# A change to a kernel

A Trainium2 kernel in raw Bass for eight cores. Each change is traced through the code before it is run; then its result is given, and at the end why.

## The inputs

From the reference program:

~~~python
kernel_name = 'mk_recurrent_d1_jaxref_1024_2796e7'
def setup_inputs(seed: int = 0):
    np.random.seed(seed)
    _w = jnp.asarray
    def _L0_attn_setup():
        import jax, jax.numpy as jnp
        import numpy as np
        PALACE_N = 64
        PALACE_BLOCK = 8
        def _palace_base():
            pid = jnp.arange(PALACE_N) // PALACE_BLOCK
            intra = pid[:, None] == pid[None, :]
            return jnp.where(intra, 1.0, 0.5).astype(jnp.float32)
        def _get_mask(T, inter_palace_weight):
            base = _palace_base()
            ii = jnp.arange(T) % PALACE_N
            base_T = base[ii[:, None], ii[None, :]]
            intra = (base_T == 1.0).astype(jnp.float32)
            inter = (base_T < 1.0).astype(jnp.float32)
            return intra + jax.nn.sigmoid(inter_palace_weight) * inter
        key = jax.random.key(seed)
        ks = jax.random.split(key, 5)
        B, T, D = (4, 2048, 1024)
        x = jax.random.normal(ks[0], (B, T, D), dtype=jnp.float32)
        s = 1.0 / np.sqrt(D)
        Wq = jax.random.normal(ks[1], (D, D), dtype=jnp.float32) * s
        Wk = jax.random.normal(ks[2], (D, D), dtype=jnp.float32) * s
        Wv = jax.random.normal(ks[3], (D, D), dtype=jnp.float32) * s
        inter_palace_weight = jnp.float32(0.1)
        return {'x': x, 'Wq': Wq, 'Wk': Wk, 'Wv': Wv, 'inter_palace_weight': inter_palace_weight}
    _L0_attn_in = _L0_attn_setup()
    def _L0_ffn_setup():
        import jax, jax.numpy as jnp
        import numpy as np
        EPS = 1e-05
        def _quantize(W):
            gamma = jnp.mean(jnp.abs(W))
            return jnp.clip(jnp.round(W / (gamma + EPS)), -1.0, 1.0)
        key = jax.random.key(seed)
        k_x, k_w1, k_b1, k_w2, k_b2 = jax.random.split(key, 5)
        n_embd = 1024
        d_ff = 4 * n_embd
        B, S = (4, 4096)
        bound1 = 1.0 / np.sqrt(n_embd)
        bound2 = 1.0 / np.sqrt(d_ff)
        x = jax.random.normal(k_x, (B, S, n_embd), dtype=jnp.float32)
        W1 = jax.random.uniform(k_w1, (d_ff, n_embd), jnp.float32, -bound1, bound1)
        b1 = jax.random.uniform(k_b1, (d_ff,), jnp.float32, -bound1, bound1)
        W2 = jax.random.uniform(k_w2, (n_embd, d_ff), jnp.float32, -bound2, bound2)
        b2 = jax.random.uniform(k_b2, (n_embd,), jnp.float32, -bound2, bound2)
        return {'x': x, 'W1': W1, 'b1': b1, 'W2': W2, 'b2': b2}
    _L0_ffn_in = _L0_ffn_setup()
    _d = {
        "L0_attn_x": _L0_attn_in["x"],
        "L0_attn_Wq": _L0_attn_in["Wq"],
        "L0_attn_Wk": _L0_attn_in["Wk"],
        "L0_attn_Wv": _L0_attn_in["Wv"],
        "L0_attn_inter_palace_weight": _L0_attn_in["inter_palace_weight"],
        "L0_ffn_W1": _L0_ffn_in["W1"],
        "L0_ffn_b1": _L0_ffn_in["b1"],
        "L0_ffn_W2": _L0_ffn_in["W2"],
        "L0_ffn_b2": _L0_ffn_in["b2"],
    }
    _x0 = _d["L0_attn_x"]
    _d["L0_attn_x"] = jax.random.normal(jax.random.fold_in(jax.random.key(seed), 1), (8, 2048, 1024), dtype=_x0.dtype)
    del _x0
    return _d
~~~

## The kernel

This version passes the check below.

~~~python
import contextlib
import numpy as np
import concourse.bass as bass
import concourse.mybir as mybir
from concourse.bass_utils import run_bass_kernel_spmd
F32 = mybir.dt.float32
BF16 = mybir.dt.bfloat16
AF = mybir.ActivationFunctionType
ALU = mybir.AluOpType
AX = mybir.AxisListType
T, D, F = 2048, 1024, 4096
H, HD = 16, 64
HP = H // 2
DC = D // 128
KC = T // 128
TS = T // 512
NQ = 4
FCQ = F // NQ // 128
NITP = HP * TS
NGR = NITP * KC // 2
NGAM = F * D // (128 * 2048)
ARENA = 206816
XR = 4
PR = 4
QR = 4
SR = 3
GR = 3
ER = 8
PRE = [("K", 0, 0), ("Q", 0), ("K", 0, 1), ("K", 0, 2), ("K", 0, 3)]
FFN = []
for _q in range(NQ):
    FFN += [("F1", _q, fc, ts) for fc in range(FCQ) for ts in range(TS)]
    FFN += [("F2", _q, dc, ts) for dc in range(DC) for ts in range(TS)]
F_OF = {u: i for i, u in enumerate(FFN)}
THR_SLOT = (30, 58)
FFN_FROM = 32
def build_slots():
    slot = [None] * NGR
    for i in range(1, NITP):
        slot[8 * i - 3] = ("Q", i)
    for hp in range(1, HP):
        for ts, back in enumerate((16, 13, 10, 7)):
            slot[32 * hp - back] = ("K", hp, ts)
    for k in range(2):
        assert slot[THR_SLOT[k]] is None
        slot[THR_SLOT[k]] = ("THR", k)
    free = [g for g in range(NGR) if slot[g] is None]
    vs = [("V", tc) for tc in range(KC)]
    fs = list(FFN)
    for g in free:
        if vs:
            slot[g] = vs.pop(0)
        elif g >= FFN_FROM:
            slot[g] = fs.pop(0)
    return slot, fs
SLOT, TAIL = build_slots()
UNITS = PRE + [u for u in SLOT if u is not None] + TAIL
NPRE = len(PRE)
NATT = len(UNITS) - len(TAIL)
U_OF = {u: i for i, u in enumerate(UNITS)}
LASTF2 = [("F2", NQ - 1, dc, ts) for dc in range(DC) for ts in range(TS)]
BANK = [6 + i % 2 if i < NATT else (i - NATT) % 8 for i in range(len(UNITS))]
ON_ACT = {u for u in TAIL if u[0] == "F1"} | set(LASTF2)
EV_AT = {}
_n = [0, 0]
for _u in UNITS:
    _n[_u in ON_ACT] += 1
    EV_AT[_u] = _n[_u in ON_ACT]
GAM_AT = {}
for _i in range(NGAM):
    GAM_AT.setdefault(4 + (3 * _i) // 2, []).append(_i)
for _i in range(NGAM):
    GAM_AT.setdefault(29 + (7 * _i) // 4, []).append(NGAM + _i)
THR_EV = {THR_SLOT[0] + 1: 0, THR_SLOT[1] + 1: 1}
NQZ = len(FFN) // 4
def quant_after(f):
    return f // 4 + 2 if f % 4 == 1 and f // 4 + 2 < NQZ else None
STAGE = []
for _g in range(NGR + 1):
    STAGE += [("gam", i) for i in GAM_AT.get(_g, [])]
    if THR_EV.get(_g) == 0:
        STAGE += [("qz", 0), ("qz", 1)]
    if _g >= 1 and SLOT[_g - 1] in F_OF:
        if quant_after(F_OF[SLOT[_g - 1]]) is not None:
            STAGE.append(("qz", quant_after(F_OF[SLOT[_g - 1]])))
for _u in TAIL:
    if quant_after(F_OF[_u]) is not None:
        STAGE.append(("qz", quant_after(F_OF[_u])))
assert len(STAGE) == 2 * NGAM + NQZ
def perm_for(t):
    pid = (np.arange(t) % 64) // 8
    return np.argsort(pid, kind="stable")
def build_nc():
    nc = bass.Bass("TRN2", target_bir_lowering=False)
    xP = nc.dram_tensor("xP", [T, D], F32, kind="ExternalInput").ap()
    xT = nc.dram_tensor("xT", [D, T], F32, kind="ExternalInput").ap()
    wqd = nc.dram_tensor("wqb", [HP * 128, DC * 128], F32, kind="ExternalInput").ap()
    wkd = nc.dram_tensor("wkb", [HP * 128, DC * 128], F32, kind="ExternalInput").ap()
    wvd = nc.dram_tensor("wvb", [2 * 128, DC * 512], F32, kind="ExternalInput").ap()
    w1d = nc.dram_tensor("w1b", [F, D], F32, kind="ExternalInput").ap()
    w2d = nc.dram_tensor("w2b", [F, D], F32, kind="ExternalInput").ap()
    b1d = nc.dram_tensor("b1r", [128, F // 128], F32, kind="ExternalInput").ap()
    b2d = nc.dram_tensor("b2r", [128, DC], F32, kind="ExternalInput").ap()
    ipwd = nc.dram_tensor("ipw", [128, 1], F32, kind="ExternalInput").ap()
    idd = nc.dram_tensor("ident", [128, 128], BF16, kind="ExternalInput").ap()
    outT = nc.dram_tensor("outT", [D, T], F32, kind="ExternalOutput").ap()
    arena = nc.alloc_sbuf_tensor("arena", [128, ARENA], mybir.dt.uint8).ap()
    def at(off, cols, dtype):
        return arena[0:128, off:off + cols * (2 if dtype == BF16 else 4)].bitcast(dtype)
    vt = at(2 * T, HP * KC * 192, BF16)
    s_of = [at(0 if p == 0 else 2 * T + 2 * KC * 192 * (p - 1), T, BF16) for p in range(HP)]
    o = 2 * T + 2 * HP * KC * 192
    o_xn = o
    xn = at(o, DC * T, BF16)
    o += 2 * DC * T
    o_att = o
    qb = [at(o + 2048 * i, 1024, BF16) for i in range(2)]
    o += 4096
    kb = [at(o + 2 * T * i, T, BF16) for i in range(2)]
    o += 4 * T
    pt = [at(o + 2048 * i, 1024, BF16) for i in range(PR)]
    o += 2048 * PR
    wq = at(o, 1024, BF16)
    wk = at(o + 2048, 1024, BF16)
    o += 4096
    un = [at(o + 1024 * i, 512, BF16) for i in range(2)]
    lnd = at(o + 2048, 512, F32)
    rcp = at(o + 4096, 512, BF16)
    o += 5120
    xr = [at(o_xn + 2048 * i, 512, F32) for i in range(ER)]
    ot = [at(o_att + 2048 * i, 512, F32) for i in range(ER)]
    cb = at(o_att + 2048 * ER, 512, F32)
    gb = [at(o_att + 2048 * ER + 2048 + 1024 * i, 512, BF16) for i in range(2)]
    assert o_att + 2048 * ER + 4096 <= o
    o_y = o
    y = at(o, DC * T, BF16)
    o += 2 * DC * T
    o_h = o
    h = at(o, FCQ * T, BF16)
    o += 2 * FCQ * T
    gam = [at(o_y + 8192 * i, 2048, F32) for i in range(GR)]
    wv = [at(o_h + 20480, DC * 512, BF16), at(o_y + 8192 * GR, DC * 512, BF16)]
    xs = [at(o_h + 4096 * i, 1024, F32) for i in range(XR)]
    xh = [at(o_h + 16384 + 2048 * i, 1024, BF16) for i in range(2)]
    stg = [at(o + 4096 * i, 1024, F32) for i in range(SR)]
    o += 4096 * SR
    wz = [at(o + 2048 * i, 1024, BF16) for i in range(QR)]
    o += 2048 * QR
    lt = at(o, 1024, BF16)
    o += 2048
    ident = at(o, 128, BF16)
    o += 256
    b1r = at(o, F // 128, F32)
    o += 128
    b2r = at(o, DC, F32)
    o += 32
    gred = at(o, 2 * NGAM, F32)
    o += 128
    gsum = [at(o + 32 * i, 1, F32) for i in range(2)]
    thr = [at(o + 64 + 32 * i, 1, F32) for i in range(2)]
    thrn = [at(o + 128 + 32 * i, 1, F32) for i in range(2)]
    o += 192
    onesf = at(o, 128, F32)
    o += 512
    ipwt, sge, sgp, sig, epsT = [at(o + 32 * i, 1, F32) for i in range(5)]
    o += 160
    bst = [at(o + 64 * i, 12, F32) for i in range(2)]
    o += 128
    bmv = [at(o + 32 * i, 2, F32) for i in range(2)]
    lnv = [at(o + 64 + 32 * i, 1, F32) for i in range(2)]
    rsd = [at(o + 128 + 32 * i, 1, F32) for i in range(2)]
    o += 192
    biasm4 = at(o, 1, F32)
    o += 32
    assert o <= ARENA, o
    PS = nc.alloc_psum_tensor("PS", [128, 4096], F32).ap()
    PSh = PS.bitcast(BF16)
    def bank(i):
        return PS[:, 512 * i:512 * (i + 1)]
    def v_a(hp, kc):
        return vt[:, 192 * (hp * KC + kc):192 * (hp * KC + kc) + 128]
    def v_b(hp, kc):
        return vt[:, 192 * (hp * KC + kc) + 64:192 * (hp * KC + kc) + 192]
    def v_heads(half, kc):
        return vt.rearrange("p (h k a c) -> p h k a c", h=HP, k=KC, a=3)[:, 4 * half:4 * half + 4, kc, 0:3:2, :]
    es = contextlib.ExitStack()
    def sem(name):
        return es.enter_context(nc.semaphore(name))
    d_id, d_b1, d_b2, d_ipw = sem("d_id"), sem("d_b1"), sem("d_b2"), sem("d_ipw")
    d_x = [sem(f"d_x{i}") for i in range(XR)]
    d_wv = [sem(f"d_wv{i}") for i in range(2)]
    d_wq, d_wk = sem("d_wq"), sem("d_wk")
    d_gam = [sem(f"d_gam{i}") for i in range(GR)]
    d_stg = [sem(f"d_stg{i}") for i in range(SR)]
    d_xr = [sem(f"d_xr{i}") for i in range(ER)]
    d_out = [sem(f"d_out{i}") for i in range(ER)]
    p_tr, p_v, p_u, p_s, p_pv = sem("p_tr"), sem("p_v"), sem("p_u"), sem("p_s"), sem("p_pv")
    a_sg, a_lnv, a_rs, a_xn, a_v = sem("a_sg"), sem("a_lnv"), sem("a_rs"), sem("a_xn"), sem("a_v")
    a_exp, a_ln, a_rc, a_u = sem("a_exp"), sem("a_ln"), sem("a_rc"), sem("a_u")
    v_c, v_sg, v_st, v_mv, v_xh = sem("v_c"), sem("v_sg"), sem("v_st"), sem("v_mv"), sem("v_xh")
    v_u, v_n, v_s = sem("v_u"), sem("v_n"), sem("v_s")
    v_gam, v_gs, v_thr, v_lt, v_qz = sem("v_gam"), sem("v_gs"), sem("v_thr"), sem("v_lt"), sem("v_qz")
    v_cb, v_o = sem("v_cb"), sem("v_o")
    def wait_out_of_psum(e, units):
        on_v = [EV_AT[u] for u in units if u not in ON_ACT]
        on_a = [EV_AT[u] for u in units if u in ON_ACT]
        if on_v:
            e.wait_ge(v_u, max(on_v))
        if on_a:
            e.wait_ge(a_u, max(on_a))
    def sync_program(e):
        e.dma_start(out=xs[0][:], in_=xP[0:128, :]).then_inc(d_x[0], 16)
        e.dma_start(out=ident[:], in_=idd[:]).then_inc(d_id, 16)
        e.dma_start(out=ipwt[:], in_=ipwd[:]).then_inc(d_ipw, 16)
        e.dma_start(out=b1r[:], in_=b1d[:]).then_inc(d_b1, 16)
        e.dma_start(out=b2r[:], in_=b2d[:]).then_inc(d_b2, 16)
        for tc in range(1, KC):
            if tc >= XR:
                e.wait_ge(v_xh, tc - XR + 1)
            e.dma_start(out=xs[tc % XR][:], in_=xP[tc * 128:(tc + 1) * 128, :]).then_inc(d_x[tc % XR], 16)
        for kind, i in STAGE:
            if kind == "gam":
                src = (w1d if i < NGAM else w2d)[256 * (i % NGAM):256 * (i % NGAM + 1), :]
                if i >= GR:
                    e.wait_ge(v_gam, i - GR + 1)
                e.dma_start(out=gam[i % GR][:], in_=src.rearrange("(b p) n -> p b n", p=128)
                            ).then_inc(d_gam[i % GR], 16)
            else:
                qi, j = i // 16, i % 16
                row = (qi * 8 + j % 8) * 128
                if i >= SR:
                    e.wait_ge(v_qz, i - SR + 1)
                e.dma_start(out=stg[i % SR][:], in_=(w1d if j < 8 else w2d)[row:row + 128, :]
                            ).then_inc(d_stg[i % SR], 16)
    def gpsimd_program(e):
        e.dma_start(out=wv[0][:], in_=wvd[0:128, :]).then_inc(d_wv[0], 16)
        e.dma_start(out=wk[:], in_=wkd[0:128, :]).then_inc(d_wk, 16)
        e.dma_start(out=wq[:], in_=wqd[0:128, :]).then_inc(d_wq, 16)
        e.wait_ge(v_xh, KC - 4)
        e.dma_start(out=wv[1][:], in_=wvd[128:256, :]).then_inc(d_wv[1], 16)
        for hp in range(1, HP):
            e.wait_ge(p_u, U_OF[("K", hp - 1, TS - 1)] + 1)
            e.dma_start(out=wk[:], in_=wkd[hp * 128:(hp + 1) * 128, :]).then_inc(d_wk, 16)
            e.wait_ge(p_u, U_OF[("Q", hp * TS - 1)] + 1)
            e.dma_start(out=wq[:], in_=wqd[hp * 128:(hp + 1) * 128, :]).then_inc(d_wq, 16)
        e.wait_ge(v_s, NITP)
        e.wait_ge(p_u, U_OF[("F1", NQ - 1, FCQ - 1, TS - 1)] + 1)
        for i in range(len(LASTF2) + ER):
            if i >= ER:
                n = i - ER
                dc, ts = LASTF2[n][2], LASTF2[n][3]
                e.wait_ge(v_o, n + 1)
                e.dma_start(out=outT[dc * 128:(dc + 1) * 128, ts * 512:(ts + 1) * 512],
                            in_=ot[n % ER][:]).then_inc(d_out[n % ER], 16)
            if i < len(LASTF2):
                dc, ts = LASTF2[i][2], LASTF2[i][3]
                e.dma_start(out=xr[i % ER][:], in_=xT[dc * 128:(dc + 1) * 128, ts * 512:(ts + 1) * 512]
                            ).then_inc(d_xr[i % ER], 16)
        for i in range(ER):
            e.wait_ge(d_out[i], 16 * (len(LASTF2) // ER))
    def tensor_program(e):
        def unit(u):
            i = U_OF[u]
            out = bank(BANK[i])
            before = [j for j in range(i) if BANK[j] == BANK[i]]
            if before:
                wait_out_of_psum(e, [UNITS[before[-1]]])
            if u[0] == "K":
                hp, ts = u[1], u[2]
                if ts == 0:
                    e.wait_ge(d_wk, 16 * (hp + 1))
                for c in range(DC):
                    mm = e.matmul(out, wk[:, c * 128:(c + 1) * 128],
                                  xn[:, c * T + ts * 512:c * T + (ts + 1) * 512],
                                  start=(c == 0), stop=(c == DC - 1))
            elif u[0] == "Q":
                hp, ts = u[1] // TS, u[1] % TS
                if ts == 0:
                    e.wait_ge(d_wq, 16 * (hp + 1))
                for c in range(DC):
                    mm = e.matmul(out, wq[:, c * 128:(c + 1) * 128],
                                  xn[:, c * T + ts * 512:c * T + (ts + 1) * 512],
                                  start=(c == 0), stop=(c == DC - 1))
            elif u[0] == "V":
                tc = u[1]
                if tc == 0:
                    e.wait_ge(d_wv[1], 16)
                for c in range(DC):
                    mm = e.matmul(out, xn[:, c * T + tc * 128:c * T + (tc + 1) * 128],
                                  wv[1][:, c * 512:(c + 1) * 512],
                                  start=(c == 0), stop=(c == DC - 1))
            elif u[0] == "THR":
                e.wait_ge(v_gs, u[1] + 1)
                mm = e.matmul(out[:, 0:1], onesf[:], gsum[u[1]][:], start=True, stop=True)
            elif u[0] == "F1":
                n = F_OF[u] // 4
                ts = u[3]
                if ts == 0:
                    e.wait_ge(v_qz, n + 1)
                for c in range(DC):
                    mm = e.matmul(out, wz[n % QR][:, c * 128:(c + 1) * 128],
                                  xn[:, c * T + ts * 512:c * T + (ts + 1) * 512],
                                  start=(c == 0), stop=(c == DC - 1))
            else:
                n = F_OF[u] // 4
                qi, dc, ts = u[1], u[2], u[3]
                last = qi == NQ - 1
                if ts == 0:
                    e.wait_ge(v_qz, n + 1)
                if dc == 0:
                    wait_out_of_psum(e, [("F1", qi, fc, ts) for fc in range(FCQ)])
                if last:
                    wait_out_of_psum(e, [("F2", qi - 1, dc, ts)])
                    e.matmul(out, ident[:], y[:, dc * T + ts * 512:dc * T + (ts + 1) * 512],
                             start=True, stop=False)
                for c in range(FCQ):
                    mm = e.matmul(out, wz[n % QR][:, c * 128:(c + 1) * 128],
                                  h[:, c * T + ts * 512:c * T + (ts + 1) * 512],
                                  start=(c == 0 and not last), stop=(c == FCQ - 1))
            mm.then_inc(p_u, 1)
        def transposes(tc):
            e.wait_ge(v_xh, tc + 1)
            if tc >= 2:
                e.wait_ge(a_xn, tc - 1)
            for c in range(DC):
                mm = e.transpose(PSh[:, 1024 * (tc % 2) + 128 * c:1024 * (tc % 2) + 128 * (c + 1)],
                                 xh[tc % 2][:, c * 128:(c + 1) * 128], ident[:])
            mm.then_inc(p_tr, 1)
        def v_first(tc):
            e.wait_ge(a_xn, tc + 1)
            if tc >= 2:
                e.wait_ge(a_v, tc - 1)
            for c in range(DC):
                mm = e.matmul(bank(2 + tc % 2), xn[:, c * T + tc * 128:c * T + (tc + 1) * 128],
                              wv[0][:, c * 512:(c + 1) * 512], start=(c == 0), stop=(c == DC - 1))
            mm.then_inc(p_v, 1)
        e.wait_ge(d_id, 16)
        for tc in range(KC):
            transposes(tc)
            if tc == 1:
                e.wait_ge(d_wv[0], 16)
            if tc >= 1:
                v_first(tc - 1)
            if tc >= 4 and tc % 4 == 0:
                unit(("K", 0, tc // 4 - 1))
                if tc == 4:
                    unit(("Q", 0))
        v_first(KC - 1)
        unit(("K", 0, TS - 1))
        def scores(g):
            itp, j = g // 8, g % 8
            hp, qs = itp // TS, itp % TS
            if g == 0:
                e.wait_ge(a_xn, KC)
                e.wait_ge(a_v, KC)
            if j == 0:
                wait_out_of_psum(e, [("Q", itp)])
            if j % 2 == 0 and qs == 0:
                wait_out_of_psum(e, [("K", hp, j // 2)])
            q0, q1 = 256, 768
            step = None
            if j // 2 == qs:
                q0, step = (0, 512) if j % 2 == 0 else (256, 512)
            for kc in (2 * j, 2 * j + 1):
                gi = itp * KC + kc
                b = 2 * (kc % 2)
                if gi >= 2:
                    e.wait_ge(a_exp, gi - 1)
                for hh in range(2):
                    rows = slice(64 * hh, 64 * hh + 64)
                    if step is None:
                        rhs = qb[itp % 2][rows, q0:q1]
                    else:
                        rhs = qb[itp % 2].rearrange("p (b s c) -> p b s c", b=2, s=2)[rows, :, q0 // 256, :]
                    mm = e.matmul(bank(b + hh), kb[hp % 2][rows, kc * 128:(kc + 1) * 128], rhs,
                                  start=True, stop=True, tile_position=(64 * hh, 0))
                mm.then_inc(p_s, 1)
        def pv(g):
            itp, j = g // 8, g % 8
            hp = itp // TS
            if j == 0 and itp >= 1:
                e.wait_ge(v_n, 2 * itp)
                e.wait_ge(a_ln, 2 * itp)
            if g == HP // 2 * TS * 8:
                wait_out_of_psum(e, [("V", tc) for tc in range(KC)])
            for kc in (2 * j, 2 * j + 1):
                gi = itp * KC + kc
                e.wait_ge(a_exp, gi + 1)
                e.matmul(bank(4), v_a(hp, kc), pt[gi % PR][:, 0:512], start=(kc == 0), stop=(kc == KC - 1))
                e.matmul(bank(5), v_b(hp, kc), pt[gi % PR][:, 512:1024], start=(kc == 0),
                         stop=(kc == KC - 1)).then_inc(p_pv, 1)
        e.wait_ge(v_c, 4)
        for g in range(NGR):
            scores(g)
            if g >= 1:
                pv(g - 1)
            if SLOT[g] is not None:
                unit(SLOT[g])
        pv(NGR - 1)
        for n, u in enumerate(TAIL):
            if n == 0:
                e.wait_ge(a_exp, NITP * KC)
            if n == 4:
                e.wait_ge(v_n, 2 * NITP)
                e.wait_ge(a_ln, 2 * NITP)
            unit(u)
    def scalar_program(e):
        e.wait_ge(d_ipw, 16)
        e.activation(out=sge[:], in_=ipwt[:], func=AF.Exp, scale=-1.0).then_inc(a_sg, 1)
        def to_xn(tc):
            e.wait_ge(p_tr, tc + 1)
            e.activation(out=xn.rearrange("p (c t) -> p c t", c=DC)[:, :, tc * 128:(tc + 1) * 128],
                         in_=PSh[:, 1024 * (tc % 2):1024 * (tc % 2 + 1)].rearrange("p (c t) -> p c t", c=DC),
                         func=AF.Copy).then_inc(a_xn, 1)
        def to_vt(tc):
            e.wait_ge(p_v, tc + 1)
            e.activation(out=v_heads(0, tc), in_=bank(2 + tc % 2).rearrange("p (h a c) -> p h a c", h=4, a=2),
                         func=AF.Copy).then_inc(a_v, 1)
        e.wait_ge(v_c, 2)
        for tc in range(KC):
            e.wait_ge(v_mv, tc + 1)
            e.activation(out=lnv[tc % 2][:], in_=bmv[tc % 2][:, 1:2], func=AF.Ln,
                         bias=epsT[:, 0:1]).then_inc(a_lnv, 1)
            e.wait_ge(a_lnv, tc + 1)
            if tc >= 2:
                e.wait_ge(v_xh, tc - 1)
            e.activation(out=rsd[tc % 2][:], in_=lnv[tc % 2][:], func=AF.Exp, scale=-0.5).then_inc(a_rs, 1)
            if tc >= 1:
                to_xn(tc - 1)
            if tc >= 2:
                to_vt(tc - 2)
        to_xn(KC - 1)
        to_vt(KC - 2)
        to_vt(KC - 1)
        def exps(gi):
            b = 1024 * (gi % 2)
            e.wait_ge(p_s, gi + 1)
            if gi >= PR:
                e.wait_ge(p_pv, gi - PR + 1)
            e.activation(out=pt[gi % PR][:], in_=PS[:, b:b + 1024], func=AF.Exp,
                         scale=0.125, bias=biasm4[:, 0:1]).then_inc(a_exp, 1)
        def ln_den(itp):
            e.wait_ge(p_pv, (itp + 1) * KC)
            e.activation(out=lnd[0:64, :], in_=bank(4)[64:128, :], func=AF.Ln).then_inc(a_ln, 1)
            e.activation(out=lnd[64:128, :], in_=bank(5)[0:64, :], func=AF.Ln).then_inc(a_ln, 1)
        def recip(itp):
            e.wait_ge(a_ln, 2 * itp + 2)
            if itp >= 1:
                e.wait_ge(v_s, itp)
            e.activation(out=rcp[:], in_=lnd[:], func=AF.Exp, scale=-1.0).then_inc(a_rc, 1)
        for g in range(NGR):
            exps(2 * g)
            if g >= 8 and g % 8 == 0:
                ln_den(g // 8 - 1)
            exps(2 * g + 1)
            if g >= 8 and g % 8 == 1:
                recip(g // 8 - 1)
        ln_den(NITP - 1)
        recip(NITP - 1)
        e.wait_ge(d_b1, 16)
        for u in TAIL:
            if u[0] == "F1":
                qi, fc, ts = u[1], u[2], u[3]
                e.wait_ge(p_u, U_OF[u] + 1)
                e.activation(out=h[:, fc * T + ts * 512:fc * T + (ts + 1) * 512], in_=bank(BANK[U_OF[u]]),
                             func=AF.Relu, bias=b1r[:, qi * FCQ + fc:qi * FCQ + fc + 1]).then_inc(a_u, 1)
            elif u in ON_ACT:
                n = LASTF2.index(u)
                e.wait_ge(p_u, U_OF[u] + 1)
                if n >= 2:
                    e.wait_ge(v_cb, n - 1)
                else:
                    e.wait_ge(v_s, NITP)
                e.activation(out=gb[n % 2][:], in_=bank(BANK[U_OF[u]]), func=AF.Silu).then_inc(a_u, 1)
    def vector_program(e):
        e.memset(epsT[:], 1e-5).then_inc(v_c, 1)
        e.memset(biasm4[:], -4.0).then_inc(v_c, 1)
        e.memset(vt.rearrange("p (h a c) -> p h a c", a=3, c=64)[:, :, 1, :], 1.0).then_inc(v_c, 1)
        e.memset(onesf[:], 1.0).then_inc(v_c, 1)
        def stats(tc):
            e.wait_ge(d_x[tc % XR], 16 * (tc // XR + 1))
            for i in range(2):
                e.bn_stats(out=bst[tc % 2][:, 6 * i:6 * i + 6],
                           in_=xs[tc % XR][:, 512 * i:512 * i + 512]).then_inc(v_st, 1)
            e.wait_ge(v_st, 2 * tc + 2)
            if tc >= 2:
                e.wait_ge(a_lnv, tc - 1)
            e.bn_aggr(out=bmv[tc % 2][:], in_=bst[tc % 2][:]).then_inc(v_mv, 1)
        def normalise(tc):
            e.wait_ge(a_rs, tc + 1)
            e.wait_ge(v_mv, tc + 1)
            if tc >= 2:
                e.wait_ge(p_tr, tc - 1)
            e.tensor_scalar(out=xh[tc % 2][:], in0=xs[tc % XR][:], scalar1=bmv[tc % 2][:, 0:1],
                            scalar2=rsd[tc % 2][:, 0:1], op0=ALU.subtract, op1=ALU.mult).then_inc(v_xh, 1)
        def out_of_psum(u):
            i = U_OF[u]
            src = bank(BANK[i])
            e.wait_ge(p_u, i + 1)
            if u[0] == "K":
                hp, ts = u[1], u[2]
                if hp >= 2:
                    e.wait_ge(p_s, (hp - 1) * TS * KC)
                e.tensor_copy(out=kb[hp % 2][:, ts * 512:(ts + 1) * 512], in_=src).then_inc(v_u, 1)
            elif u[0] == "Q":
                itp = u[1]
                if itp == 0:
                    e.wait_ge(v_sg, 2)
                if itp >= 2:
                    e.wait_ge(p_s, (itp - 1) * KC)
                e.tensor_single_scalar(out=qb[itp % 2][:, 256:768], in_=src, scalar=sig[:, 0:1], op=ALU.mult)
                e.tensor_copy(out=qb[itp % 2].rearrange("p (a c) -> p a c", a=4)[:, 0:4:3, :],
                              in_=src.rearrange("p (a c) -> p a c", a=2)).then_inc(v_u, 1)
            elif u[0] == "V":
                e.tensor_copy(out=v_heads(1, u[1]), in_=src.rearrange("p (h a c) -> p h a c", h=4, a=2)).then_inc(v_u, 1)
            elif u[0] == "THR":
                k = u[1]
                e.tensor_scalar(out=thr[k][:], in0=src[:, 0:1], scalar1=0.5 / (D * F), scalar2=0.5e-5,
                                op0=ALU.mult, op1=ALU.add).then_inc(v_u, 1)
                e.wait_ge(v_u, EV_AT[u])
                e.tensor_single_scalar(out=thrn[k][:], in_=thr[k][:], scalar=-1.0, op=ALU.mult).then_inc(v_thr, 1)
            elif u[0] == "F1":
                qi, fc, ts = u[1], u[2], u[3]
                if F_OF[u] == 0:
                    e.wait_ge(d_b1, 16)
                e.tensor_scalar(out=h[:, fc * T + ts * 512:fc * T + (ts + 1) * 512], in0=src,
                                scalar1=b1r[:, qi * FCQ + fc:qi * FCQ + fc + 1], scalar2=0.0,
                                op0=ALU.add, op1=ALU.max).then_inc(v_u, 1)
            else:
                qi, dc, ts = u[1], u[2], u[3]
                yt = y[:, dc * T + ts * 512:dc * T + (ts + 1) * 512]
                if qi == 0:
                    if (dc, ts) == (0, 0):
                        e.wait_ge(d_b2, 16)
                    e.tensor_single_scalar(out=yt, in_=src, scalar=b2r[:, dc:dc + 1], op=ALU.add).then_inc(v_u, 1)
                else:
                    e.wait_ge(v_u, EV_AT[("F2", qi - 1, dc, ts)])
                    e.tensor_tensor(out=yt, in0=yt, in1=src, op=ALU.add).then_inc(v_u, 1)
        def absolute_sum(i):
            e.wait_ge(d_gam[i % GR], 16 * (i // GR + 1))
            e.tensor_reduce(out=gred[:, i:i + 1], in_=gam[i % GR][:], axis=AX.X, op=ALU.add,
                            apply_absolute_value=True).then_inc(v_gam, 1)
            if i % NGAM == NGAM - 1:
                k = i // NGAM
                e.wait_ge(v_gam, i + 1)
                e.tensor_reduce(out=gsum[k][:], in_=gred[:, k * NGAM:(k + 1) * NGAM], axis=AX.X,
                                op=ALU.add).then_inc(v_gs, 1)
        def quantise(n):
            k = n // 8 % 2
            e.wait_ge(v_thr, k + 1)
            e.wait_ge(d_stg[n % SR], 16 * (n // SR + 1))
            if n >= 1:
                e.wait_ge(v_qz, n)
            e.tensor_single_scalar(out=lt[:], in_=stg[n % SR][:], scalar=thrn[k][:, 0:1],
                                   op=ALU.is_lt).then_inc(v_lt, 1)
            e.wait_ge(v_lt, n + 1)
            if n >= QR:
                e.wait_ge(p_u, U_OF[FFN[4 * (n - QR) + 3]] + 1)
            e.scalar_tensor_tensor(out=wz[n % QR][:], in0=stg[n % SR][:], scalar=thr[k][:, 0:1], in1=lt[:],
                                   op0=ALU.is_gt, op1=ALU.subtract).then_inc(v_qz, 1)
        def numerators(itp):
            e.wait_ge(p_pv, (itp + 1) * KC)
            e.tensor_copy(out=un[itp % 2][0:64, :], in_=bank(4)[0:64, :]).then_inc(v_n, 1)
            e.tensor_copy(out=un[itp % 2][64:128, :], in_=bank(5)[64:128, :]).then_inc(v_n, 1)
        def attended(itp):
            hp, qs = itp // TS, itp % TS
            e.wait_ge(a_rc, itp + 1)
            e.wait_ge(v_n, 2 * itp + 2)
            e.tensor_tensor(out=s_of[hp][:, qs * 512:(qs + 1) * 512], in0=un[itp % 2][:],
                            in1=rcp[:], op=ALU.mult).then_inc(v_s, 1)
        def result(n):
            dc, ts = LASTF2[n][2], LASTF2[n][3]
            e.wait_ge(a_u, EV_AT[LASTF2[n]])
            if n == 0:
                e.wait_ge(v_s, NITP)
            if n >= 1:
                e.wait_ge(v_o, n)
            e.tensor_tensor(out=cb[:], in0=gb[n % 2][:], in1=s_of[dc][:, ts * 512:(ts + 1) * 512],
                            op=ALU.mult).then_inc(v_cb, 1)
            e.wait_ge(d_xr[n % ER], 16 * (n // ER + 1))
            if n >= ER:
                e.wait_ge(d_out[n % ER], 16 * (n // ER))
            e.wait_ge(v_cb, n + 1)
            e.tensor_tensor(out=ot[n % ER][:], in0=cb[:], in1=xr[n % ER][:], op=ALU.add).then_inc(v_o, 1)
        stats(0)
        for tc in range(KC):
            if tc + 1 < KC:
                stats(tc + 1)
            normalise(tc)
            if tc == 0:
                e.wait_ge(a_sg, 1)
                e.tensor_single_scalar(out=sgp[:], in_=sge[:], scalar=1.0, op=ALU.add).then_inc(v_sg, 1)
                e.wait_ge(v_sg, 1)
                e.reciprocal(out=sig[:], in_=sgp[:]).then_inc(v_sg, 1)
            if tc >= 6 and tc % 4 == 2:
                out_of_psum(("K", 0, tc // 4 - 1))
                if tc == 6:
                    out_of_psum(("Q", 0))
        out_of_psum(("K", 0, TS - 1))
        for g in range(NGR + 1):
            done = SLOT[g - 1] if g >= 1 else None
            if done is not None:
                out_of_psum(done)
            if g >= 8 and g % 8 == 0:
                numerators(g // 8 - 1)
            if g >= 8 and g % 8 == 2:
                attended(g // 8 - 1)
            for i in GAM_AT.get(g, []):
                absolute_sum(i)
            if THR_EV.get(g) == 0:
                quantise(0)
                quantise(1)
            if done in F_OF and quant_after(F_OF[done]) is not None:
                quantise(quant_after(F_OF[done]))
        attended(NITP - 1)
        for u in TAIL:
            if u not in ON_ACT:
                out_of_psum(u)
            elif u[0] == "F2":
                result(LASTF2.index(u))
            if quant_after(F_OF[u]) is not None:
                quantise(quant_after(F_OF[u]))
    with nc.Block() as block:
        block.tensor(tensor_program)
        block.scalar(scalar_program)
        block.vector(vector_program)
        block.sync(sync_program)
        block.gpsimd(gpsimd_program)
    es.close()
    return nc
def _blocks(wT, rows, cols):
    k, n = wT.shape[0] // rows, wT.shape[1] // cols
    return np.ascontiguousarray(wT.reshape(k, rows, n, cols).transpose(2, 1, 0, 3)).reshape(n * rows, k * cols)
def _prep_inputs(x, Wq, Wk, Wv, ipw, W1, b1, W2, b2):
    import ml_dtypes
    perm = perm_for(T)
    wqb = _blocks(np.asarray(Wq, dtype=np.float32).T, 128, 128)
    wkb = _blocks(np.asarray(Wk, dtype=np.float32).T, 128, 128)
    wvb = _blocks(np.asarray(Wv, dtype=np.float32).T, 128, 512)
    w1b = _blocks(np.asarray(W1, dtype=np.float32).T, 128, 128)
    w2T = np.asarray(W2, dtype=np.float32).T
    w2b = np.concatenate([_blocks(w2T[q * (F // NQ):(q + 1) * (F // NQ)], 128, 128) for q in range(NQ)])
    b1r = np.ascontiguousarray(np.asarray(b1, dtype=np.float32).reshape(F // 128, 128).T)
    b2r = np.ascontiguousarray(np.asarray(b2, dtype=np.float32).reshape(D // 128, 128).T)
    ipw_ = np.full((128, 1), np.asarray(ipw, dtype=np.float32).reshape(()), dtype=np.float32)
    ident = np.eye(128, dtype=ml_dtypes.bfloat16)
    x = np.asarray(x, dtype=np.float32)
    in_maps = []
    for c in range(x.shape[0]):
        xP = np.ascontiguousarray(x[c][perm])
        in_maps.append({"xP": xP, "xT": np.ascontiguousarray(xP.T), "wqb": wqb, "wkb": wkb, "wvb": wvb,
                        "w1b": w1b, "w2b": w2b, "b1r": b1r, "b2r": b2r, "ipw": ipw_, "ident": ident})
    return in_maps, perm
def kernel(L0_attn_x, L0_attn_Wq, L0_attn_Wk, L0_attn_Wv, L0_attn_inter_palace_weight,
           L0_ffn_W1, L0_ffn_b1, L0_ffn_W2, L0_ffn_b2):
    in_maps, perm = _prep_inputs(L0_attn_x, L0_attn_Wq, L0_attn_Wk, L0_attn_Wv,
                                 L0_attn_inter_palace_weight, L0_ffn_W1, L0_ffn_b1,
                                 L0_ffn_W2, L0_ffn_b2)
    nc = build_nc()
    B = len(in_maps)
    res = run_bass_kernel_spmd(nc, in_maps, core_ids=list(range(B)))
    out = np.empty((B, T, D), dtype=np.float32)
    for c in range(B):
        out[c][perm] = np.asarray(res.results[c]["outT"]).T
    return out
~~~

## The check

Each version is built for the chip and then run in the instruction-level simulator with its race detector on. The run must end, and the outputs must be finite and agree with the reference within bounds. A version can fail by a data race, a semaphore race, a deadlock, NaN or inf, wrong values, a read of memory that it has not written, or a refusal by the build. The simulator fills memory that was never written with NaN and refuses most reads of bytes that still belong to an earlier tile. The race detector takes semaphore waits and drains, with what follows from them, as order. Queue order serves between TensorE's matmuls and transposes, except in the row-tile case below; on another engine it does not order a compute instruction's write after an earlier compute instruction's read, whatever the distance. It also counts as data races, when nothing orders them, two engines on one PSUM bank and 32-partition quadrant, reads included; two matmuls from different row tiles of one tiling mode into one bank and quadrant; and two Pool instructions in which different Q7 cores both read or both write the same 16 partitions, the cores being counted from each operand's start partition. A wait on an engine's compute instruction covers its earlier compute instructions. Most reads of SBUF or PSUM bytes last written under another tensor's name are refused, padding included.

## Change 1, to the kernel above

~~~diff
--- before.py
+++ after.py
@@ -129,9 +129,9 @@
     o += 5120
     xr = [at(o_xn + 2048 * i, 512, F32) for i in range(ER)]
     ot = [at(o_att + 2048 * i, 512, F32) for i in range(ER)]
-    cb = at(o_att + 2048 * ER, 512, F32)
-    gb = [at(o_att + 2048 * ER + 2048 + 1024 * i, 512, BF16) for i in range(2)]
-    assert o_att + 2048 * ER + 4096 <= o
+    cb = [at(o_att + 2048 * (ER + i), 512, F32) for i in range(3)]
+    gb = [at(o_att + 2048 * (ER + 3) + 1024 * i, 512, BF16) for i in range(2)]
+    assert o_att + 2048 * (ER + 4) <= o
     o_y = o
     y = at(o, DC * T, BF16)
     o += 2 * DC * T
@@ -201,6 +201,7 @@
     v_u, v_n, v_s = sem("v_u"), sem("v_n"), sem("v_s")
     v_gam, v_gs, v_thr, v_lt, v_qz = sem("v_gam"), sem("v_gs"), sem("v_thr"), sem("v_lt"), sem("v_qz")
     v_cb, v_o = sem("v_cb"), sem("v_o")
+    g_one = sem("g_one")
     def wait_out_of_psum(e, units):
         on_v = [EV_AT[u] for u in units if u not in ON_ACT]
         on_a = [EV_AT[u] for u in units if u in ON_ACT]
@@ -209,15 +210,16 @@
         if on_a:
             e.wait_ge(a_u, max(on_a))
     def sync_program(e):
-        e.dma_start(out=xs[0][:], in_=xP[0:128, :]).then_inc(d_x[0], 16)
-        e.dma_start(out=ident[:], in_=idd[:]).then_inc(d_id, 16)
-        e.dma_start(out=ipwt[:], in_=ipwd[:]).then_inc(d_ipw, 16)
-        e.dma_start(out=b1r[:], in_=b1d[:]).then_inc(d_b1, 16)
-        e.dma_start(out=b2r[:], in_=b2d[:]).then_inc(d_b2, 16)
-        for tc in range(1, KC):
+        for tc in range(KC):
             if tc >= XR:
                 e.wait_ge(v_xh, tc - XR + 1)
             e.dma_start(out=xs[tc % XR][:], in_=xP[tc * 128:(tc + 1) * 128, :]).then_inc(d_x[tc % XR], 16)
+            if tc == 0:
+                e.dma_start(out=ident[:], in_=idd[:]).then_inc(d_id, 16)
+            if tc == XR - 1:
+                e.dma_start(out=ipwt[:], in_=ipwd[:]).then_inc(d_ipw, 16)
+                e.dma_start(out=b1r[:], in_=b1d[:]).then_inc(d_b1, 16)
+                e.dma_start(out=b2r[:], in_=b2d[:]).then_inc(d_b2, 16)
         for kind, i in STAGE:
             if kind == "gam":
                 src = (w1d if i < NGAM else w2d)[256 * (i % NGAM):256 * (i % NGAM + 1), :]
@@ -232,7 +234,16 @@
                     e.wait_ge(v_qz, i - SR + 1)
                 e.dma_start(out=stg[i % SR][:], in_=(w1d if j < 8 else w2d)[row:row + 128, :]
                             ).then_inc(d_stg[i % SR], 16)
+        for i, u in enumerate(LASTF2):
+            dc, ts = u[2], u[3]
+            e.wait_ge(v_o, i + 1)
+            e.dma_start(out=outT[dc * 128:(dc + 1) * 128, ts * 512:(ts + 1) * 512],
+                        in_=ot[i % ER][:]).then_inc(d_out[i % ER], 16)
+        for i in range(ER):
+            e.wait_ge(d_out[i], 16 * (len(LASTF2) // ER))
     def gpsimd_program(e):
+        e.memset(vt.rearrange("p (h a c) -> p h a c", a=3, c=64)[:, :, 1, :], 1.0).then_inc(g_one, 1)
+        e.wait_ge(d_x[0], 16)
         e.dma_start(out=wv[0][:], in_=wvd[0:128, :]).then_inc(d_wv[0], 16)
         e.dma_start(out=wk[:], in_=wkd[0:128, :]).then_inc(d_wk, 16)
         e.dma_start(out=wq[:], in_=wqd[0:128, :]).then_inc(d_wq, 16)
@@ -243,21 +254,13 @@
             e.dma_start(out=wk[:], in_=wkd[hp * 128:(hp + 1) * 128, :]).then_inc(d_wk, 16)
             e.wait_ge(p_u, U_OF[("Q", hp * TS - 1)] + 1)
             e.dma_start(out=wq[:], in_=wqd[hp * 128:(hp + 1) * 128, :]).then_inc(d_wq, 16)
-        e.wait_ge(v_s, NITP)
         e.wait_ge(p_u, U_OF[("F1", NQ - 1, FCQ - 1, TS - 1)] + 1)
-        for i in range(len(LASTF2) + ER):
+        for i, u in enumerate(LASTF2):
+            dc, ts = u[2], u[3]
             if i >= ER:
-                n = i - ER
-                dc, ts = LASTF2[n][2], LASTF2[n][3]
-                e.wait_ge(v_o, n + 1)
-                e.dma_start(out=outT[dc * 128:(dc + 1) * 128, ts * 512:(ts + 1) * 512],
-                            in_=ot[n % ER][:]).then_inc(d_out[n % ER], 16)
-            if i < len(LASTF2):
-                dc, ts = LASTF2[i][2], LASTF2[i][3]
-                e.dma_start(out=xr[i % ER][:], in_=xT[dc * 128:(dc + 1) * 128, ts * 512:(ts + 1) * 512]
-                            ).then_inc(d_xr[i % ER], 16)
-        for i in range(ER):
-            e.wait_ge(d_out[i], 16 * (len(LASTF2) // ER))
+                e.wait_ge(v_o, i - ER + 1)
+            e.dma_start(out=xr[i % ER][:], in_=xT[dc * 128:(dc + 1) * 128, ts * 512:(ts + 1) * 512]
+                        ).then_inc(d_xr[i % ER], 16)
     def tensor_program(e):
         def unit(u):
             i = U_OF[u]
@@ -389,7 +392,8 @@
                 e.matmul(bank(4), v_a(hp, kc), pt[gi % PR][:, 0:512], start=(kc == 0), stop=(kc == KC - 1))
                 e.matmul(bank(5), v_b(hp, kc), pt[gi % PR][:, 512:1024], start=(kc == 0),
                          stop=(kc == KC - 1)).then_inc(p_pv, 1)
-        e.wait_ge(v_c, 4)
+        e.wait_ge(v_c, 3)
+        e.wait_ge(g_one, 1)
         for g in range(NGR):
             scores(g)
             if g >= 1:
@@ -405,8 +409,6 @@
                 e.wait_ge(a_ln, 2 * NITP)
             unit(u)
     def scalar_program(e):
-        e.wait_ge(d_ipw, 16)
-        e.activation(out=sge[:], in_=ipwt[:], func=AF.Exp, scale=-1.0).then_inc(a_sg, 1)
         def to_xn(tc):
             e.wait_ge(p_tr, tc + 1)
             e.activation(out=xn.rearrange("p (c t) -> p c t", c=DC)[:, :, tc * 128:(tc + 1) * 128],
@@ -429,6 +431,9 @@
                 to_xn(tc - 1)
             if tc >= 2:
                 to_vt(tc - 2)
+            if tc == XR:
+                e.wait_ge(d_ipw, 16)
+                e.activation(out=sge[:], in_=ipwt[:], func=AF.Exp, scale=-1.0).then_inc(a_sg, 1)
         to_xn(KC - 1)
         to_vt(KC - 2)
         to_vt(KC - 1)
@@ -475,7 +480,6 @@
     def vector_program(e):
         e.memset(epsT[:], 1e-5).then_inc(v_c, 1)
         e.memset(biasm4[:], -4.0).then_inc(v_c, 1)
-        e.memset(vt.rearrange("p (h a c) -> p h a c", a=3, c=64)[:, :, 1, :], 1.0).then_inc(v_c, 1)
         e.memset(onesf[:], 1.0).then_inc(v_c, 1)
         def stats(tc):
             e.wait_ge(d_x[tc % XR], 16 * (tc // XR + 1))
@@ -568,26 +572,27 @@
             e.wait_ge(v_n, 2 * itp + 2)
             e.tensor_tensor(out=s_of[hp][:, qs * 512:(qs + 1) * 512], in0=un[itp % 2][:],
                             in1=rcp[:], op=ALU.mult).then_inc(v_s, 1)
-        def result(n):
+        def product(n):
             dc, ts = LASTF2[n][2], LASTF2[n][3]
             e.wait_ge(a_u, EV_AT[LASTF2[n]])
             if n == 0:
                 e.wait_ge(v_s, NITP)
-            if n >= 1:
-                e.wait_ge(v_o, n)
-            e.tensor_tensor(out=cb[:], in0=gb[n % 2][:], in1=s_of[dc][:, ts * 512:(ts + 1) * 512],
+            if n >= 3:
+                e.wait_ge(v_o, n - 2)
+            e.tensor_tensor(out=cb[n % 3][:], in0=gb[n % 2][:], in1=s_of[dc][:, ts * 512:(ts + 1) * 512],
                             op=ALU.mult).then_inc(v_cb, 1)
+        def result(n):
             e.wait_ge(d_xr[n % ER], 16 * (n // ER + 1))
             if n >= ER:
                 e.wait_ge(d_out[n % ER], 16 * (n // ER))
             e.wait_ge(v_cb, n + 1)
-            e.tensor_tensor(out=ot[n % ER][:], in0=cb[:], in1=xr[n % ER][:], op=ALU.add).then_inc(v_o, 1)
+            e.tensor_tensor(out=ot[n % ER][:], in0=cb[n % 3][:], in1=xr[n % ER][:], op=ALU.add).then_inc(v_o, 1)
         stats(0)
         for tc in range(KC):
             if tc + 1 < KC:
                 stats(tc + 1)
             normalise(tc)
-            if tc == 0:
+            if tc == XR + 1:
                 e.wait_ge(a_sg, 1)
                 e.tensor_single_scalar(out=sgp[:], in_=sge[:], scalar=1.0, op=ALU.add).then_inc(v_sg, 1)
                 e.wait_ge(v_sg, 1)
@@ -617,9 +622,13 @@
             if u not in ON_ACT:
                 out_of_psum(u)
             elif u[0] == "F2":
-                result(LASTF2.index(u))
+                n = LASTF2.index(u)
+                product(n)
+                if n >= 1:
+                    result(n - 1)
             if quant_after(F_OF[u]) is not None:
                 quantise(quant_after(F_OF[u]))
+        result(len(LASTF2) - 1)
     with nc.Block() as block:
         block.tensor(tensor_program)
         block.scalar(scalar_program)
~~~

### Trace

1. Hunks in order.
- `cb` becomes three slots. `gb` moves up, and the area limit becomes `2048 * (ER + 4)`.
- A new semaphore `g_one` is added.
- Sync: the x loads become one loop, with `ident` after tc 0 and `ipw`, `b1r`, `b2r` after tc 3. After the `STAGE` loop, sync now issues the 32 output stores and the final `d_out` waits.
- Gpsimd: it memsets the ones columns of `vt` and waits `d_x[0]` before the weight loads. It loses `wait_ge(v_s, NITP)` and the stores, and keeps the `xr` loads.
- Tensor: `v_c` 4 becomes 3, plus `g_one` 1.
- Scalar: the `sge` Exp moves to the end of tc 4.
- Vector: the `vt` memset goes. `result` splits into `product` and `result`, run one unit apart. `sgp`/`sig` move to tc 5.

2. Space and aliases for `cb`/`gb`. Offsets from `o_att`: `qb` 0–4096, `kb` to 12288, `pt` to 20480, `wq` to 22528, `wk` to 24576, `un` to 26624, and the region ends at 29696. Now `ot` takes 0–16384, `cb` 16384–22528 and `gb` 22528–24576. The assert compares 24576 with 29696 and holds.
   New aliases are `cb[0..1]` on `pt[2..3]`, `cb[2]` on `wq`, and `gb` on `wk`. Can PE still be reading `wq` when product(2) writes it? Product waits `a_u` for its unit. Scalar raised that after `p_u` of an F2 unit, and all Q and K matmuls precede it on PE. The loads into `wq` and `wk` were awaited by PE through `d_wq` and `d_wk`. For `gb`, scalar's own `p_u` wait gives the same cover. Ordered.

3. The ones memset on Pool. The target is SBUF bf16, one write operand, legal on that engine. Its middle 64 columns of each 192 are disjoint from those written by `v_heads` (`a` index 0 and 2). Readers are the `pv` matmuls, behind `e.wait_ge(g_one, 1)`. Later `s_of[p]` writes over `vt` come from `attended`, behind `a_rc`, `a_ln`, `p_pv` and so behind PE's wait. `v_c` now totals 3, and the `v_c` 3 wait covers `onesf`. Scalar's `v_c` 2 still covers `epsT` and `biasm4`.

4. Gpsimd's `wait_ge(d_x[0], 16)`. Could the tc 4 load help meet it? That load waits `v_xh` 1, which follows vector's `d_x[0]` 16 wait in stats(0). The first load alone supplies the 16.

5. The sigmoid move. Scalar at tc 4 waits `d_ipw`, loaded after x chunk 3, then raises `a_sg`. Vector needs it at tc 5, after normalise(5), which itself needs scalar's tc 5 `a_rs`. Before that scalar needs `p_tr` 4 and `p_v` 3, which PE gives by tc 3. Q(0) is evacuated at tc 6 behind `v_sg` 2, which is raised at tc 5. No cycle here.

6. `xr` loads without `v_s`. `xr` covers `o_xn` to +16384, inside `xn`, whose last reader is the last F1, awaited through `p_u`. For i = 8, the wait `v_o` 1 covers result(0)'s read of slot 0. The dropped wait protected nothing in `xn`.

7. The split pair. product(3) writes `cb[0]` after `v_o` 1, that is after result(0) read it. Scalar's `gb` reuse at n = 2 waits `v_cb` 1, product(0). result(n) waits `v_cb` n+1. The slot counts agree.

8. Output stores on sync. They sit behind the whole `STAGE` loop, so the question is whether every `STAGE` wait can be met before vector first needs a store. FFN has 4 × (32 + 32) = 256 units, and NQZ = 64. LASTF2 holds f = 224..255. The last stage entries are qz 61, 62, 63, each with `e.wait_ge(v_qz, i - SR + 1)`: qz 62 needs 60, and qz 63 needs 61, which is quantise(60) finished.

9. When does quantise(60) run? `quant_after(f)` gives 60 for f // 4 = 58 with f % 4 == 1, so f = 233, n = 9 in LASTF2. quantise(59) is at f = 229, n = 5. The vector body for n = 9 is, in order: `product(n)`, `result(n - 1)`, then `quantise(quant_after(F_OF[u]))`. So result(8) stands ahead of quantise(60) on vector's queue.

10. What does result(8) wait on? With n = 8 ≥ ER it runs `e.wait_ge(d_out[n % ER], 16 * (n // ER))`, that is `d_out[0]` ≥ 16. Only store 0 raises `d_out[0]`, and store 0 is now on sync, after qz 63. At that moment `v_qz` is 60 (quantise 0..59). Sync therefore has issued qz 62 and is held at qz 63 on `v_qz` ≥ 61.
    Vector waits for sync's store 0. Sync waits for vector's quantise(60), which is behind vector's wait. Each queue runs its waits in program order, so neither moves.

11. Could something else free it? `v_qz` is raised only in `quantise`, on vector, and `d_out` only by sync's stores. Sync cannot skip ahead: `for i, u in enumerate(LASTF2)` begins after the `for kind, i in STAGE` loop. In the old code the stores were on gpsimd, apart from the stage loads, so this edge is new. Is the earlier tail free of it? result(0) to result(7) have n < ER and do not wait on `d_out`, so the run reaches n = 9. The loop is certain on every schedule.

12. Weighing up. The aliases, memset, sigmoid move and `cb` ring are each closed by waits. The store queue forms a closed cycle late in the tail: result(8) → `d_out[0]` → sync's qz 63 → `v_qz` 61 → quantise(60) → result(8). No data race or build refusal was found ahead of it. The forecast is a deadlock.

Verdict before the run: it deadlocks (chance of passing: 3 in 100).

### Result

The version deadlocked.

~~~text
DeadlockException: Deadlock detected!
simulate(): machine quiescent with 5 timeline(s) still parked — deadlock:
  Core 0: DVE waits for SP, SP waits for DVE.
  Core 0: DVE is stuck at I-10380 (EventSemaphore, just before kernel.py:589): d_out0 (Sem126) is 0 and must be >= 16. SP I-10790 (DMACopy, kernel.py:240) would add 16, but comes 3 instructions after I-10787, where SP is stuck; 3 more instructions would add to it.
  Core 0: SP is stuck at I-10787 (EventSemaphore, just before kernel.py:235): v_qz (Sem160) is 60 and must be >= 61. DVE I-10389 (TensorScalarPtr, kernel.py:563) would add 1, but comes 9 instructions after I-10380, where DVE is stuck; 3 more instructions would add to it.
  Core 0: ACT is stuck at I-8723 (EventSemaphore, just before kernel.py:479): v_cb (Sem161) is 10 and must be >= 11. DVE I-10392 (TensorTensor, kernel.py:582) would add 1, but comes 12 instructions after I-10380, where DVE is stuck; 21 more instructions would add to it.
  Core 0: PE is stuck at I-6572 (EventSemaphore, just before kernel.py:317): v_qz (Sem160) is 60 and must be >= 61. DVE I-10389 (TensorScalarPtr, kernel.py:563) would add 1, but comes 9 instructions after I-10380, where DVE is stuck; 3 more instructions would add to it.
  Core 0: PL is stuck at I-10923 (EventSemaphore, just before kernel.py:262): v_o (Sem162) is 8 and must be >= 9. DVE I-10382 (TensorTensor, kernel.py:589) would add 1, but comes 2 instructions after I-10380, where DVE is stuck; 23 more instructions would add to it.
~~~

## Trying a fix

Step 10 found this fault: DVE's `d_out0` at 0, needing 16, and SP's `v_qz` at 60, needing 61, are its cycle; ACT, PE and PL wait behind DVE. Ordering `quantise(60)` before `result(8)` breaks it while keeping stores on sync.

~~~diff
--- before.py
+++ after.py
@@ -625,8 +625,8 @@
                 n = LASTF2.index(u)
                 product(n)
-                if n >= 1:
-                    result(n - 1)
             if quant_after(F_OF[u]) is not None:
                 quantise(quant_after(F_OF[u]))
+            if u in LASTF2[1:]:
+                result(n - 1)
         result(len(LASTF2) - 1)
     with nc.Block() as block:
~~~

At n = 9, `quantise(60)` needs the loaded qz 60 and the F2 unit f = 227, already finished. It raises `v_qz` to 61, so sync issues qz 63 and then store 0, which releases `result(8)`. Later stores need only earlier results. The reordered instructions share no written buffer and keep their waits. The remaining risk is a race in the tail, which the deadlock had kept from running. Chance of passing: 93 in 100.

The patched version passed the check.

The pass confirms that the cycle is gone and that the rest of the tail runs clean; the patched version was not run on a chip. It cures the fault, with the stores still on sync. Given up: six results now follow a quantisation, and store 0 still queues behind qz 63; by the code, issuing it before qz 63 would also do (not run). "the tail, which the deadlock had kept from running": much of the tail had run, on vector up to `product(9)`.

## Why change 1 failed

Each queue runs its waits in program order, so a wait also holds back everything queued behind it. The Trainium skill's DMA page ("DMA: Bandwidth & Descriptors") puts a DMA's semaphore wait on the issuing sequencer, and its page on debugging hangs names unsatisfiable waits as a cause. Before the change gpsimd issued the stores, apart from the stage loads on sync. A chip should hang too (not run).

The trace in hindsight. The forecast was right, and by the real cause. Steps 8 to 10 decided it: they name the two waits that the message reports. Steps 8 and 9 hold, and so does the cycle of step 10, but its "Only store 0 raises `d_out[0]`" is false: stores 8, 16 and 24 raise it too. They come later on sync, so they cannot free the wait. One detail of step 2 is false, without effect: `cb[0]` on `pt[2]` is not a new alias, since the old `cb` lay at the same offset. The result settles step 11: nothing else freed the loop. The first run stopped before the tail ended; the patched version, which keeps the `cb` ring, the Pool memset, the sigmoid move and the stores on sync, runs to the end and supports steps 2 to 7. No step rested on left-out lines.

To carry over. When stores move to a queue that also issues loads, check whether any wait ahead of a store needs an instruction that is itself queued, directly or through other queues, behind a wait for that store's completion.
